# A change to a kernel

A Trainium2 kernel in raw Bass for eight cores. Each change is traced through the code before it is run; then its result is given, and at the end why.

## The inputs

From the reference program:

~~~python
kernel_name = 'mk_cond_seq_d1_seqx_r2_7b0f0c'
~~~

The reference program's inputs, by name, type and shape, before any split over the cores:

~~~text
x: float32 [2, 2048, 512]
cond_1024: float32 [2, 512]
L0_cond_ln1_w: float32 [512]
L0_cond_ln1_b: float32 [512]
L0_cond_ln2_w: float32 [512]
L0_cond_ln2_b: float32 [512]
L0_cond_ada_w: float32 [512, 3072]
L0_cond_ada_b: float32 [3072]
L0_cond_qkv_w: float32 [512, 1536]
L0_cond_qkv_b: float32 [1536]
L0_cond_proj_w: float32 [512, 512]
L0_cond_proj_b: float32 [512]
L0_cond_fc1_w: float32 [512, 2048]
L0_cond_fc1_b: float32 [2048]
L0_cond_fc2_w: float32 [2048, 512]
L0_cond_fc2_b: float32 [512]
~~~

## The kernel

This version passes the check below. Parts that the changes do not touch are left out, as marked.

~~~python
from contextlib import ExitStack
import numpy as np
import concourse.bass as bass
from concourse import mybir
F32 = mybir.dt.float32
F32R = mybir.dt.float32r
ALU = mybir.AluOpType
ACT = mybir.ActivationFunctionType
AX_X = mybir.AxisListType.X
NCORES = 8
P = 128
B, L, D = 2, 2048, 512
H, HD = 16, 32
FF = 4 * D
LN_EPS = 1e-5
KT = D // P
FT = FF // P
PER_ROW = NCORES // B
CH = L // PER_ROW
NCH = L // CH
TT = CH // P
HG = P // HD
NG = H // HG
NKT = L // P
SCALE = 1.0 / float(np.sqrt(np.float32(HD)))
NADA = 6
STACK = 3 * HD
C_COND, C_LN1W, C_LN1B, C_LN2W, C_LN2B = 0, 4, 8, 12, 16
C_ADAB = 20
C_QKVB = C_ADAB + NADA * KT
C_FC1B = C_QKVB + 3 * KT
N_COLS = C_FC1B + FT
OUT = []
# ... lines 34 to 42 left out
U = {item: u for u, item in enumerate(OUT)}
FIRST = [U[("k", c, 0)] for c in range(NCH)] + [len(OUT)]
KQ = [item for item in OUT if item[0] in "kq"]
NBANK = 3
NST = 3
# ... lines 48 to 52 left out
RING = 4
LAG = 2
PAIRS, QUADS = NKT // 2, NKT // 4
LAST = NG - 1
EARLY = 4
def split_terms(a_hi, a_lo, b_hi, b_lo):
    return ((a_hi, b_hi), (a_hi, b_lo), (a_lo, b_hi))
# ... lines 60 to 64 left out
def maxima_in_phase1(u):
    counts = [n for chunk in MX_INSIDE for n in chunk]
    at = sum(counts[:u])
# ... lines 68 to 97 left out
def build(nc, ins, out):
    with ExitStack() as ctx:
        def sb(name, shape, dt=F32):
            return ctx.enter_context(nc.sbuf_tensor(name, shape, dt))
        def sem(name):
            return ctx.enter_context(nc.semaphore(name))
        k_dram = nc.dram_tensor("k_dram", [NG, 2, P, L], F32)
        q_dram = nc.dram_tensor("q_dram", [NG, 2, P, CH], F32)
        rec_dram = nc.dram_tensor("rec_dram", [HG, CH], F32)
        ident = sb("ident", [P, P])
        pick4 = sb("pick4", [P, P])
        ones = sb("ones", [P, HD])
        minus_half = sb("minus_half", [P, 1])
        scrap = sb("scrap", [P, 2])
        cols = sb("cols", [P, N_COLS])
        expc, den, rden, silu = sb("expc", [P, KT]), sb("den", [P, KT]), sb("rden", [P, KT]), sb("silu", [P, KT])
        silu_rep = sb("silu_rep", [P, KT, HD])
# ... lines 115 to 120 stand in the diff
        mrow = sb("mrow", [MXQ, P], F32R)
        den_flat, rec_flat = sb("den_flat", [P, HG * CH // P]), sb("rec_flat", [P, HG * CH // P])
        gates = sb("gates", [P, 2, D])
        W = [P, KT, D]
        full = [STACK + 1, HG, L]
        r = overlay(nc, ctx, "stack_a", [("ks0", full, F32R)],
                    [("wp_raw", W, F32), ("wp_hi", W, F32R), ("a_hi", W, F32R), ("xres", [P, TT, D], F32)],
                    [("wp_lo", W, F32R), ("wp_hi_", W, F32R), ("bp_bc", [P, D], F32)],
# ... lines 129 to 149 stand in the diff
                     + [("aT", [P, NG, CH], F32), ("rec", [P, CH], F32)],
                     [(f"w1_raw{n}", W, F32) for n in (1, 2, 3)] + [("h2_hi", W, F32R)]
                     + [(f"w1_hi{n}", W, F32R) for n in (1, 2, 3)] + [("h2_lo", W, F32R)] + [("a_lo", [P, NG, CH], F32R)],
                     [(f"w1_lo{n}", W, F32R) for n in (1, 2, 3)])
        ks, vs, qs = [r["ks0"], r["ks1"]], r["vs"], [r[f"qs{n}"] for n in range(3)]
        w_raw = [r[f"w{n}_raw"] for n in "kqv"]
        w_hi = [r[f"w{n}_hi"] for n in "kqv"]
# ... lines 157 to 163 stand in the diff
        wp_raw, wp_hi, wp_lo, xres, bp_bc, b2_bc = r["wp_raw"], r["wp_hi"], r["wp_lo"], r["xres"], r["bp_bc"], rec
        w1_raw, w1_hi, w1_lo = ([r[f"w1_{h}{n}"] for n in range(4)] for h in ("raw", "hi", "lo"))
        w2_raw, w2_hi, w2_lo = ([r[f"w2_{h}{n}"] for n in range(4)] for h in ("raw", "hi", "lo"))
# ... lines 167 to 169 left out
        bank = [ctx.enter_context(nc.psum_tensor(f"bank{n}", [P, CH], F32)) for n in range(8)]
        mx_ps, ring_ps = bank[0:3], bank[3:6]
        tr_ps = [b[:, :].rearrange("p (k t) -> p k t", k=KT) for b in bank[6:8]]
        tr_first = tr_ps + [b[:, :].rearrange("p (k t) -> p k t", k=KT) for b in (mx_ps[2], ring_ps[2])]
# ... lines 174 to 179 left out
        w_loaded = [None] + [sem(f"w_loaded{n}") for n in (1, 2)]
        wk_loaded = [sem(f"wk_loaded{n}") for n in range(2)]
        x_loaded = [sem(f"x_loaded{n}") for n in range(2)]
        k_stored = [sem(f"k_stored{n}") for n in range(NG)]
        q_stored = [sem(f"q_stored{n}") for n in range(NG)]
        k_loaded = [[sem(f"k_loaded{g}_{n}") for n in range(NCH)] for g in range(NG)]
        q_loaded = [sem(f"q_loaded{n}") for n in range(NG)]
        ones_copied = sem("ones_copied")
        m_loaded = [sem(f"m_loaded{n}") for n in range(NG)]
        tail_loaded, wp_loaded, b2_loaded = sem("tail_loaded"), sem("wp_loaded"), sem("b2_loaded")
        w1_loaded = [sem(f"w1_loaded{n}") for n in range(4)]
        w2_loaded = [sem(f"w2_loaded{n}") for n in range(4)]
        out_stored = sem("out_stored")
        zeroed, pick_zeroed, consts_set, ident_done, ones_set = sem("zeroed"), sem("pick_zeroed"), sem("consts_set"), sem("ident_done"), sem("ones_set")
# ... lines 194 to 203 stand in the diff
        s_full, exp_done, values_done, sums_done = sem("s_full"), sem("exp_done"), sem("values_done"), sem("sums_done")
        pool_pairs = sem("pool_pairs")
        o_copied, den_copied, rec_done, norm_done = sem("o_copied"), sem("den_copied"), sem("rec_done"), sem("norm_done")
        den_spread, rec_stored, rec_loaded, den_turned, rec_spread, rec_turned = sem("den_spread"), sem("rec_stored"), sem("rec_loaded"), sem("den_turned"), sem("rec_spread"), sem("rec_turned")
        wp_gated, wp_hi_done, wp_lo_done, res_biased = sem("wp_gated"), sem("wp_hi_done"), sem("wp_lo_done"), sem("res_biased")
        w1_hi_done, w1_lo_done = sem("w1_hi_done"), sem("w1_lo_done")
        w2_gated, w2_hi_done, w2_lo_done = sem("w2_gated"), sem("w2_hi_done"), sem("w2_lo_done")
        a_hi_done, a_hi_tiles, a_lo_done = sem("a_hi_done"), sem("a_hi_tiles"), sem("a_lo_done")
        proj_full, x1_done, xm_done, xm_turned, h32m_done = sem("proj_full"), sem("x1_done"), sem("xm_done"), sem("xm_turned"), sem("h32m_done")
        h2_hi_done, h2_done, f_full, g32_done, g_hi_done, g_done = (sem(n) for n in ("h2_hi_done", "h2_done", "f_full", "g32_done", "g_hi_done", "g_done"))
# ... lines 214 to 216 left out
        def stored(n):
            kind, c, g = KQ[n]
# ... lines 219 to 226 left out
        def turn_bank(n):
            return tr_first[n] if n < TT else tr_ps[n % 2]
# ... lines 229 to 242 left out
        def _(sp):
# ... lines 244 to 247 left out
            def load_ada(n):
                sp.dma_start(ada[n][:, :, :], ins["ada_w"][n].rearrange("(k p) n -> p k n", p=P)).then_inc(ada_loaded[n], 16)
            def load_wk(n):
                half = slice(2 * n, 2 * n + 2)
                sp.dma_start(w_raw[0][:, half, :], ins["qkv_w"].rearrange("(k p) n -> p k n", p=P)[:, half, D:2 * D]).then_inc(wk_loaded[n], 16)
            def stage_out(n, u):
                kind, c, g = KQ[n]
                sp.wait_ge(*freed(u))
                dst = k_dram[g, :, :, c * CH:(c + 1) * CH] if kind == "k" else q_dram[g, :, :, :]
# ... lines 257 to 267 left out
            def store_max(s):
                sp.wait_ge(mx_free, turn_use(s) + 1)
                sp.dma_start(qs[s % 3][STACK:STACK + 1, :, :].bitcast(F32).rearrange("o j (q p) -> o (j q) p", p=P),
                             mrow[:, :].bitcast(F32)).then_inc(m_loaded[s], 16)
            def invert(s):
                sp.wait_ge(den_copied, s + 1)
                sp.dma_start(den_flat[:, :], rec[0:P:HD, :].rearrange("j (r q) -> j r q", r=HD)).then_inc(den_spread, 16)
                sp.wait_ge(rec_done, s + 1)
                sp.dma_start(rec_dram[:, :].rearrange("j (r q) -> (j r) q", r=HD), rec_flat[:, :]).then_inc(rec_stored, 16)
                sp.wait_ge(rec_stored, 16 * (s + 1))
# ... lines 278 to 288 stand in the diff
            for n, piece in enumerate((2, 5)):
# ... lines 290 to 295 stand in the diff
                if kind in "kq":
                    stage_out(KQ.index((kind, c, i)), u)
                if late:
                    late()
                    late = None
                if kind == "k" and i == 0:
# ... lines 302 to 307 left out
                if c + 2 < NCH and tile_at(pos) in (4, 8):
                    load_x(2 * (c + 2) + tile_at(pos) // 8)
                if c == 0 and pos == 9:
                    sp.wait_ge(out_full, U[("q", 0, NG - 1)] + 1)
                    load_ada(2)
                    load_ada(3)
                if c == 1 and pos in (8, 11):
                    n = 4 + (pos == 11)
                    sp.wait_ge(out_full, U[("part", 1, n - 2)] + 1)
                    load_ada(n)
# ... lines 318 to 324 stand in the diff
                if s >= 1:
                    invert(s - 1)
                for c in range(NCH):
                    if c == NCH - 1:
                        store_max(s + 1)
                    sp.wait_ge(s_full, HG * (NKT * s + TT * (c + 1)))
# ... lines 331 to 349 left out
            for n in range(1, 4):
                load_w1(n)
                load_w2(n)
                if n == 1:
                    sp.wait_ge(norm_done, LAST + TT)
                    sp.dma_start(b2_bc[:, :], ins["fc2_b"][None, :].to_broadcast([P, D])).then_inc(b2_loaded, 16)
            for k in range(TT):
                sp.wait_ge(out_done, k + 1)
                sp.dma_start(out_v[:, k, :], xres[:, k, :]).then_inc(out_stored, 16)
            sp.wait_ge(out_stored, 16 * TT)
        @block.gpsimd
        def _(pool):
            nc.gpsimd.memset(ident[:, :], 0.0).then_inc(zeroed, 1)
            nc.gpsimd.memset(minus_half[:, :], -0.5).then_inc(consts_set, 1)
            pool.wait_ge(zeroed, 1)
# ... lines 365 to 383 stand in the diff
                    if paired(s, p):
                        for j in range(HG):
                            add_pair(pool, s, p, j)
            for k in range(TT):
# ... lines 388 to 398 stand in the diff
                last.then_inc(sem_, 1)
# ... lines 400 to 406 stand in the diff
            def maximum(s, k):
                c, j, q = k // MXQ, k // TT % HG, k % TT
                if k == 0:
                    pe.wait_ge(q_loaded[s], 48)
                if j == 0 and q == 0:
                    pe.wait_ge(k_loaded[s][c], 48)
# ... lines 413 to 418 stand in the diff
                n = turn_use(s)
                pe.wait_ge(m16_done, s + 1)
                pe.wait_ge(mx_free, n - NBANK + 1)
                nc.tensor.transpose(mx_ps[n % NBANK][0:MXQ, 0:P], m16[:, :], ident[:, :]).then_inc(mx_full, 1)
            def output(u):
                kind, c, i = OUT[u]
                dst = ring_ps[u % NBANK]
                if u >= NBANK:
                    pe.wait_ge(*freed(u - NBANK))
                if kind == "part":
# ... lines 429 to 437 left out
                else:
# ... lines 439 to 446 left out
                    for k in range(KT):
                        h_hi, h_lo = hT_hi[c % 2][:, k, :], hT_lo[c % 2][:, k, :]
                        if kind == "v":
                            tok = slice(i * P, (i + 1) * P)
# ... lines 451 to 454 left out
                        for lhs, rhs in terms:
                            last = nc.tensor.matmul(dst[:, :], lhs, rhs, start=(n == 0), stop=(n == 3 * KT - 1))
                            n += 1
                            if n == 3 * KT:
                                last.then_inc(out_full, 1)
                            if n == first:
                                turn_max(0)
                            while given < len(inner) * (n - first) // (3 * KT - first):
                                maximum(*inner[given])
                                given += 1
# ... lines 465 to 499 stand in the diff
                    transposes(TT * (c + 1) + at // 2)
            def score(s, kt, j):
                n = HG * (NKT * s + kt) + j
                m = n - HG * NKT * LAST
                if m >= 2 * NBANK:
                    pe.wait_ge(exp_done, n - 2 * NBANK + 1)
                elif m >= NBANK:
                    pe.wait_ge(mx_free, turn_use(LAST) + 1)
                elif n < NBANK:
# ... lines 509 to 515 left out
            def values(s, kt):
# ... lines 517 to 519 left out
                for j in range(HG):
                    f = slice(s * P + j * HD, s * P + (j + 1) * HD)
                    last = nc.tensor.matmul(o_ps[j * HD:(j + 1) * HD, :], vs[:, kt, f], prob[kt % RING][:, j, :],
                                            start=(kt == 0), stop=(kt == NKT - 1))
                last.then_inc(values_done, 1)
            def key_sums(s, p, ends):
# ... lines 526 to 528 left out
                for j in range(HG):
                    last = nc.tensor.matmul(den_ps[j * HD:(j + 1) * HD, :], ones[:, :], pair[pair_slot(s, p)][:, j, :],
# ... lines 531 to 533 left out
            def direct_sums(kt):
                if kt == FIRST_DIRECT:
                    pe.wait_ge(den_copied, LAST)
                for j in range(HG):
                    last = nc.tensor.matmul(den_ps[j * HD:(j + 1) * HD, :], ones[:, :], prob[kt % RING][:, j, :],
# ... lines 539 to 546 left out
            def narrow(s, kt):
# ... lines 548 to 555 left out
                for p in range(PAIRS):
# ... lines 557 to 560 left out
                    if s == LAST and p in LAST_PAIRS and LAST_PAIR_AT[p] == kt:
                        key_sums(s, p, False)
            def proj(k, g):
                tok = slice(k * P, (k + 1) * P)
                for n, (lhs, rhs) in enumerate(split_terms(a_hi[:, g, tok], a_lo[:, g, tok], wp_hi[:, g, :], wp_lo[:, g, :])):
                    last = nc.tensor.matmul(proj_ps[k][:, :], lhs, rhs, start=(g == 0 and n == 0), stop=(g == LAST and n == 2))
                return last
            for s in range(NG):
                pe.wait_ge(m_loaded[s], 16)
# ... lines 570 to 576 stand in the diff
                    turning = s + 1 < NG and kt == TURN_AT
                    for j in range(HG):
                        part_j = todo[len(todo) * j // HG:len(todo) * (j + 1) // HG] if not turning else todo if j == HG - 1 else []
# ... lines 580 to 591 left out
            def turn_den():
                pe.wait_ge(den_copied, NG)
                for q in range(TT):
                    last = nc.tensor.transpose(den_turn[:, q, :], rec[:, q * P:(q + 1) * P], ident[:, :])
                last.then_inc(den_turned, 1)
            def turn_rec():
                pe.wait_ge(rec_spread, 1)
                for q in range(TT):
                    last = nc.tensor.transpose(rec_ps[:, q * P:(q + 1) * P], rec[:, q * P:(q + 1) * P], ident[:, :])
# ... lines 601 to 604 left out
            def turn_m(k):
# ... lines 606 to 610 left out
                for j in range(KT):
                    last = nc.tensor.transpose(tr_ps[k % 2][:, j, :], xm[k % 2][:, j * P:(j + 1) * P], ident[:, :])
# ... lines 613 to 616 left out
            def fc1(f, half=None):
                if half is None:
# ... lines 619 to 621 left out
                    tok = slice(0, CH)
                else:
                    tok = slice(half * CH // 2, (half + 1) * CH // 2)
                n, at = f // 4, slice(f % 4 * P, (f % 4 + 1) * P)
                for k in range(KT):
                    for m, (lhs, rhs) in enumerate(split_terms(w1_hi[n][:, k, at], w1_lo[n][:, k, at], h2_hi[:, k, tok], h2_lo[:, k, tok])):
                        last = nc.tensor.matmul(f_bank(f)[:, tok], lhs, rhs, start=(k == 0 and m == 0), stop=(k == KT - 1 and m == 2))
                if half != 0:
                    last.then_inc(f_full, 1)
            def fc2(f):
# ... lines 632 to 637 left out
                for k in range(TT):
                    tok = slice(k * P, (k + 1) * P)
                    for m, (lhs, rhs) in enumerate(split_terms(g_hi[f % 3][:, tok], g_lo[f % 3][:, tok], w2_hi[f // 4][:, f % 4, :], w2_lo[f // 4][:, f % 4, :])):
                        last = nc.tensor.matmul(acc_ps[k][:, :], lhs, rhs, start=(f == 0 and m == 0), stop=(f == FT - 1 and m == 2))
# ... lines 642 to 681 left out
            pe.wait_ge(h2_done, TT)
# ... lines 683 to 686 left out
                fc2(f - EARLY)
            for f in range(FT - EARLY, FT):
# ... lines 689 to 722 stand in the diff
                    n = KQ.index((kind, c, i))
# ... lines 724 to 731 stand in the diff
                elif kind == "part":
                    act.wait_ge(out_full, u + 1)
                    nc.scalar.activation(part[:, i % 2, :], src[:, :], ACT.Copy).then_inc(out_free[u % NBANK], 1)
# ... lines 735 to 741 stand in the diff
                if n >= RING:
                    act.wait_ge(values_done, n - RING + 1)
                    if paired((n - RING) // NKT, (n - RING) % NKT // 2):
                        act.wait_ge(*pair_added((n - RING) // NKT, (n - RING) % NKT // 2, j))
                nc.scalar.activation(prob[kt % RING][:, j, :], score_bank(HG * n + j)[:, :], ACT.Exp, scale=SCALE).then_inc(exp_done, 1)
            def copy_outputs(s):
                act.wait_ge(values_done, NKT * (s + 1))
                nc.scalar.activation(aT[:, s, :], o_ps[:, :], ACT.Copy).then_inc(o_copied, 1)
# ... lines 750 to 759 left out
            for s in range(NG):
                for kt in range(NKT):
# ... lines 762 to 766 left out
                            copy_denominators(s - 1)
            copy_outputs(LAST)
# ... lines 769 to 776 stand in the diff
                    act.wait_ge(values_done, NKT * NG)
                nc.scalar.activation(w2_hi[n][:, :, :], w2_raw[n][:, :, :], ACT.Copy).then_inc(w2_hi_done, 1)
            def upper_m(k):
# ... lines 780 to 782 left out
                for j in range(KT):
                    last = nc.scalar.activation(h32m[k % 2][:, j, :], tr_ps[k % 2][:, j, :], ACT.Identity,
                                                bias=mod_b[:, 1, j:j + 1], scale=mod_w[:, 1, j:j + 1])
# ... lines 786 to 796 left out
            for f in range(FT):
# ... lines 798 to 800 left out
                nc.scalar.activation(g32[f % 2][:, :], f_bank(f)[:, :], ACT.Gelu_apprx_tanh,
                                     bias=cols[:, C_FC1B + f:C_FC1B + f + 1]).then_inc(g32_done, 1)
# ... lines 803 to 807 left out
        def _(dve):
            def tile_stats(n, x, slot):
# ... lines 810 to 814 left out
                nc.vector.tensor_scalar(var_eps[:, slot:slot + 1], mv[:, slot, 1:2], LN_EPS, None, ALU.add).then_inc(eps_done, 1)
            def x_stats(n):
                dve.wait_ge(x_loaded[n // 2 % 2], 16 * (n // 4 + 1))
                tile_stats(n, x_in[n // 2 % 2][:, n % 2, :], n % TT)
            def normalise(n):
                dve.wait_ge(rstd_done, n + 1)
                if n >= 2:
                    dve.wait_ge(turned, n - 1)
# ... lines 823 to 847 stand in the diff
                dve.wait_ge(mx_full, n + 1)
                nc.vector.tensor_reduce(mpart[:, jq, c:c + 1], mx_ps[n % NBANK][:, :], AX_X, ALU.max).then_inc(mx_free, 1)
# ... lines 850 to 860 left out
            for k in range(KT):
                nc.vector.memset(pick4[k * HD:k * HD + 1, :], 1.0).then_inc(pick_done, 1)
            dve.wait_ge(cols_loaded, 16)
            dve.wait_ge(expc_done, 1)
            nc.vector.tensor_scalar(den[:, :], expc[:, :], 1.0, None, ALU.add).then_inc(den_done, 1)
            dve.wait_ge(den_done, 1)
            nc.vector.reciprocal(rden[:, :], den[:, :]).then_inc(rden_done, 1)
            dve.wait_ge(rden_done, 1)
            nc.vector.tensor_tensor(silu[:, :], cols[:, C_COND:C_COND + KT], rden[:, :], ALU.mult).then_inc(silu_done, 1)
# ... lines 870 to 895 stand in the diff
                nxt = TT * (c + 1) + at // 2
                with_tile = c + 1 < NCH and at % 2 == 0
                if with_tile and 0 <= at < 8:
                    x_stats(nxt)
# ... lines 900 to 902 left out
                    maximum(*m)
                if (0, MX - 1) in maxima_in_phase1(u):
# ... lines 905 to 913 stand in the diff
                    if i in (2, 5):
                        dve.wait_ge(bc_loaded, 32)
                        nc.vector.tensor_tensor(gates[:, i // 3, :], src[:, :], gates[:, i // 3, :], ALU.add).then_inc(out_free[b], 1)
                    else:
# ... lines 918 to 930 stand in the diff
            def late_work():
                def gate_wp():
                    dve.wait_ge(wp_loaded, 16)
                    nc.vector.tensor_tensor(wp_raw[:, :, :], wp_raw[:, :, :], gates[:, 0:1, :].to_broadcast([P, KT, D]), ALU.mult).then_inc(wp_gated, 1)
                def gate_bias():
                    dve.wait_ge(tail_loaded, 32)
                    nc.vector.tensor_tensor(bp_bc[:, :], bp_bc[:, :], gates[:, 0, :], ALU.mult).then_inc(res_biased, 1)
# ... lines 938 to 943 left out
                def wp_lower():
                    dve.wait_ge(wp_hi_done, 1)
                    nc.vector.tensor_tensor(wp_lo[:, :, :], wp_raw[:, :, :], wp_hi[:, :, :].bitcast(F32), ALU.subtract).then_inc(wp_lo_done, 1)
                def w1_upper():
                    dve.wait_ge(w1_loaded[0], 16)
                    nc.vector.tensor_copy(w1_hi[0][:, :, :], w1_raw[0][:, :, :]).then_inc(w1_hi_done, 1)
                def w1_lower():
# ... lines 951 to 962 stand in the diff
            late = late_work()
            for s in range(NG):
                for kt in range(NKT):
# ... lines 966 to 970 left out
                    if s >= 1:
                        if kt == RECIP_AT:
                            reciprocals(s - 1)
                        if kt == NORM_AT:
                            dve.wait_ge(rec_loaded, 16 * s)
                            dve.wait_ge(o_copied, s)
                            nc.vector.tensor_tensor(aT[:, s - 1, :], aT[:, s - 1, :], rec[:, :], ALU.mult).then_inc(norm_done, 1)
                    if s == LAST:
                        for work in late.get(kt, ()):
                            work()
            def normalise_a(k):
# ... lines 982 to 990 stand in the diff
                dve.wait_ge(res_biased, 2)
                nc.vector.tensor_tensor(xres[:, k, :], proj_ps[k][:, :], xres[:, k, :], ALU.add).then_inc(x1_done, 1)
                dve.wait_ge(x1_done, k + 1)
                tile_stats(NKT + k, xres[:, k, :], k)
            def normalise_m(k):
                dve.wait_ge(rstd_done, NKT + k + 1)
                if k >= 2:
                    dve.wait_ge(xm_turned, k - 1)
                nc.vector.tensor_scalar(xm[k % 2][:, :], xres[:, k, :], mv[:, k, 0:1], rstd[:, k:k + 1], ALU.subtract, ALU.mult).then_inc(xm_done, 1)
            def split_m(k):
                tok = slice(k * P, (k + 1) * P)
# ... lines 1002 to 1079 left out
def kernel(x, cond_1024, **layer):
# ... lines 1081 to 1087 left out
    for core in range(NCORES):
        b, at = core // PER_ROW, core % PER_ROW * CH
# ... lines 1090 to 1100 left out
~~~

## The check

Each version is built for the chip and then run in the instruction-level simulator with its race detector on. The run must end, and the outputs must be finite and agree with the reference within bounds. A version can fail by a data race, a semaphore race, a deadlock, NaN or inf, wrong values, a read of memory that it has not written, or a refusal by the build. The simulator fills memory that was never written with NaN and refuses most reads of bytes that still belong to an earlier tile.

## Change 1, to the kernel above

~~~diff
--- before.py
+++ after.py
@@ -115,6 +115,7 @@
         mod = sb("mod", [P, 4, KT])
         mod_t = sb("mod_t", [P, 2, KT])
         mod_w, mod_b = sb("mod_w", [P, 2, KT]), sb("mod_b", [P, 2, KT])
+        mod_b_rep, qkv_b = sb("mod_b_rep", [P, KT, HD]), sb("qkv_b", [P, 3 * KT])
         stats, mv = sb("stats", [P, TT, 6]), sb("mv", [P, TT, 2])
         var_eps, rstd = sb("var_eps", [P, TT]), sb("rstd", [P, TT])
         mpart, m16 = sb("mpart", [P, MXQ, NCH]), sb("m16", [P, MXQ])
@@ -129,21 +130,20 @@
                     [(f"g_hi{n}", [P, CH], F32R) for n in range(3)] + [(f"g_lo{n}", [P, CH], F32R) for n in range(3)]
                     + [(f"g32_{n}", [P, CH], F32) for n in range(2)])
         r |= overlay(nc, ctx, "stack_b", [("ks1", full, F32R)],
-                     [("wk_raw", W, F32), ("wk_hi", W, F32R), ("wq_raw", W, F32), ("wq_hi", W, F32R)],
-                     [("wk_lo", W, F32R), ("wk_hi_", W, F32R), ("wq_lo", W, F32R)],
+                     [("wk_lo", W, F32R), ("wk_hi", W, F32R), ("wq_raw", W, F32), ("wq_hi", W, F32R)],
+                     [("wk_sp2", [P, 2, KT, D], F32), ("wq_lo", W, F32R)],
                      [("wk_sp", [P, 2, KT, D], F32), ("ada2", W, F32), ("ada3", W, F32)],
                      [(f"w2_raw{n}", W, F32) for n in range(4)], [(f"w2_lo{n}", W, F32R) for n in range(4)])
         r |= overlay(nc, ctx, "values", [("vs", [P, NKT, D], F32)], [(f"w2_hi{n}", W, F32R) for n in range(4)])
         r |= overlay(nc, ctx, "query_stacks", [(f"qs{n}", [STACK + 1, HG, CH], F32R) for n in range(3)],
                      [("xm0", [P, D], F32), ("xm1", [P, D], F32), ("h32m0", W[:2] + [P], F32), ("h32m1", W[:2] + [P], F32),
                       ("w1_raw0", W, F32), ("w1_hi0", W, F32R)],
-                     [("qs0_sp", W, F32), ("w1_lo0", W, F32R)])
-        tile = [P, KT, P]
+                     [("qs0_sp", W, F32), ("w1_lo0", W, F32R)], [("qs01_sp", [P, 2, KT, D], F32), ("wk_raw", W, F32)])
         r |= overlay(nc, ctx, "work",
                      [("wv_raw", W, F32), ("wv_hi", W, F32R)]
                      + [(f"hT_{h}{n}", W, F32R) for n in range(2) for h in ("hi", "lo")]
                      + [(f"x_in{n}", [P, 2, D], F32) for n in range(2)] + [(f"xn{n}", [P, D], F32) for n in range(2)]
-                     + [(f"h32_{n}", tile, F32) for n in range(2)] + [(f"st{n}", [P, 2, CH], F32R) for n in range(NST)]
+                     + [(f"st{n}", [P, 2, CH], F32R) for n in range(NST)]
                      + [("part", [P, 2, D], F32)],
                      [("wv_lo", W, F32R), ("wv_sp", W, F32), ("hT_sp", W, F32), ("hT_sp2", W, F32), ("ada0", W, F32), ("ada1", W, F32)],
                      [(f"prob{n}", [P, HG, CH], F32) for n in range(RING)] + [(f"pair{n}", [P, HG, CH], F32) for n in range(4)]
@@ -157,7 +157,7 @@
         w_lo = [r[f"w{n}_lo"] for n in "kqv"]
         ada = [r["ada0"], r["ada1"], r["ada2"], r["ada3"], r["ada2"], r["ada3"]]
         hT_hi, hT_lo = [r["hT_hi0"], r["hT_hi1"]], [r["hT_lo0"], r["hT_lo1"]]
-        x_in, xn, h32 = [r["x_in0"], r["x_in1"]], [r["xn0"], r["xn1"]], [r["h32_0"], r["h32_1"]]
+        x_in, xn = [r["x_in0"], r["x_in1"]], [r["xn0"], r["xn1"]]
         st, part = [r[f"st{n}"] for n in range(NST)], r["part"]
         prob, pair = [r[f"prob{n}"] for n in range(RING)], [r[f"pair{n}"] for n in range(4)]
         aT, a_hi, a_lo, rec = r["aT"], r["a_hi"], r["a_lo"], r["rec"]
@@ -194,10 +194,10 @@
         expc_done, den_done, rden_done, silu_done, rep_done, pick_done = (sem(f"{n}_done") for n in ("expc", "den", "rden", "silu", "rep", "pick"))
         part_full, part_done, col_full, col_done = sem("part_full"), sem("part_done"), sem("col_full"), sem("col_done")
         mod_tmp, mod_done = sem("mod_tmp"), sem("mod_done")
-        wk_hi_done = [sem(f"wk_hi_done{n}") for n in range(2)]
-        wk_lo_done, w_hi_done, w_lo_done = (sem(n) for n in ("wk_lo_done", "w_hi_done", "w_lo_done"))
+        wk_hi_done, wk_lo_done, w_hi_done, w_lo_done = (sem(n) for n in ("wk_hi_done", "wk_lo_done", "w_hi_done", "w_lo_done"))
+        b_rep_done, qkv_b_done = sem("b_rep_done"), sem("qkv_b_done")
         stats_done, mv_done, eps_done, rstd_done = sem("stats_done"), sem("mv_done"), sem("eps_done"), sem("rstd_done")
-        xn_done, turned, h32_done, hT_hi_done, hT_done = sem("xn_done"), sem("turned"), sem("h32_done"), sem("hT_hi_done"), sem("hT_done")
+        xn_done, turned, hT_hi_done, hT_done = sem("xn_done"), sem("turned"), sem("hT_hi_done"), sem("hT_done")
         out_full, hi_done = sem("out_full"), sem("hi_done")
         out_free = [sem(f"out_free{n}") for n in range(NBANK)]
         mx_full, mx_free, m16_done = sem("mx_full"), sem("mx_free"), sem("m16_done")
@@ -278,11 +278,11 @@
                 sp.dma_start(rec[:, :], rec_dram[:, None, :].to_broadcast([HG, HD, CH])).then_inc(rec_loaded, 16)
             sp.dma_start(cols[:, :], ins["cols"]).then_inc(cols_loaded, 16)
             load_x(0)
-            load_ada(0)
             load_ada(1)
             load_wk(0)
+            load_wk(1)
             load_x(1)
-            load_wk(1)
+            load_ada(0)
             for n in (1, 2):
                 at = (n - 1) * 2 * D
                 sp.dma_start(w_raw[n][:, :, :], ins["qkv_w"].rearrange("(k p) n -> p k n", p=P)[:, :, at:at + D]).then_inc(w_loaded[n], 16)
@@ -290,6 +290,9 @@
                 sp.dma_start(gates[:, n, :], ins["ada_b"][None, piece * D:(piece + 1) * D].to_broadcast([P, D])).then_inc(bc_loaded, 16)
             load_x(2)
             load_x(3)
+            sp.wait_ge(consts_set, 2)
+            for n in range(2):
+                sp.dma_start(ks[0][STACK:STACK + 1, 2 * n:2 * n + 2, :].bitcast(F32).rearrange("o j (q p) -> o (j q) p", p=HD), ones[:, :]).then_inc(ones_set, 16)
             late = None
             for u, (kind, c, i) in enumerate(OUT):
                 pos = u - FIRST[c]
@@ -318,7 +321,7 @@
             sp.wait_ge(out_full, U[("k", NCH - 1, NG - 1)] + 1)
             for c in range(NCH):
                 load_k(1, c)
-            sp.wait_ge(ones_set, 1)
+            sp.wait_ge(ones_set, 32)
             sp.dma_start(ks[1][STACK:STACK + 1, :, :].bitcast(F32), ks[0][STACK:STACK + 1, :, :].bitcast(F32)).then_inc(ones_copied, 16)
             store_max(0)
             for s in range(2):
@@ -365,19 +368,11 @@
             nc.gpsimd.affine_select(out=ident[:, :], in_=ident[:, :], compare_op=ALU.not_equal, fill=1.0, base=0,
                                     pattern=[[-1, P]], channel_multiplier=1).then_inc(ident_done, 1)
             nc.gpsimd.memset(ones[:, :], 1.0).then_inc(consts_set, 1)
-            pool.wait_ge(consts_set, 2)
-            nc.gpsimd.memset(ks[0][STACK:STACK + 1, :, :].bitcast(F32), 1.0).then_inc(ones_set, 1)
-            pool.wait_ge(ones_set, 1)
             def rstds(n, slot):
                 pool.wait_ge(eps_done, n + 1)
                 nc.gpsimd.tensor_tensor(rstd[:, slot:slot + 1], var_eps[:, slot:slot + 1], minus_half[:, :], ALU.pow).then_inc(rstd_done, 1)
             pool.wait_ge(consts_set, 1)
-            for k in (0, 2):
-                rstds(k, k)
-                rstds(k + 1, k + 1)
-                pool.wait_ge(wk_hi_done[k // 2], 1)
-                nc.gpsimd.tensor_tensor(w_lo[0][:, k:k + 2, :], w_raw[0][:, k:k + 2, :], w_hi[0][:, k:k + 2, :].bitcast(F32), ALU.subtract).then_inc(wk_lo_done, 1)
-            for n in range(TT, NKT):
+            for n in range(NKT):
                 rstds(n, n % TT)
             for s in range(NG):
                 for p in range(PAIRS):
@@ -388,11 +383,13 @@
                 rstds(NKT + k, k)
         @block.tensor
         def _(pe):
+            def row_parts(dst, vec, mat, sem_):
+                for k in range(KT):
+                    last = nc.tensor.matmul(dst[k * HD:(k + 1) * HD, :], vec[:, k, :], mat[:, k, :], start=True, stop=True)
+                last.then_inc(sem_, 1)
             def partials(dst, n, sem_):
                 pe.wait_ge(ada_loaded[n], 16)
-                for k in range(KT):
-                    last = nc.tensor.matmul(dst[k * HD:(k + 1) * HD, :], silu_rep[:, k, :], ada[n][:, k, :], start=True, stop=True)
-                last.then_inc(sem_, 1)
+                row_parts(dst, silu_rep, ada[n], sem_)
             def columns(dst, n, sem_):
                 for m in range(KT):
                     last = nc.tensor.matmul(dst[:, m:m + 1], part[:, n % 2, m * P:(m + 1) * P], pick4[:, 0:1], start=True, stop=True)
@@ -400,7 +397,7 @@
             def transposes(n):
                 pe.wait_ge(xn_done, n + 1)
                 if n >= TT:
-                    pe.wait_ge(h32_done, n - 1)
+                    pe.wait_ge(hT_done, n - 1)
                 for j in range(KT):
                     last = nc.tensor.transpose(turn_bank(n)[:, j, :], xn[n % 2][:, j * P:(j + 1) * P], ident[:, :])
                 last.then_inc(turned, 1)
@@ -413,6 +410,8 @@
                 n = max_use(s, k)
                 if n >= NBANK:
                     pe.wait_ge(mx_free, n - NBANK + 1)
+                elif n == 1:
+                    pe.wait_ge(qkv_b_done, 3)
                 nc.tensor.matmul(mx_ps[n % NBANK][:, :], qs[s % 3][0:STACK, j, q * P:(q + 1) * P],
                                  ks[s % 2][0:STACK, j, c * CH:(c + 1) * CH], start=True, stop=True).then_inc(mx_full, 1)
             def turn_max(s):
@@ -465,35 +464,62 @@
                     return
                 for m in maxima_in_phase1(u):
                     maximum(*m)
+            def early_ada(at, n):
+                if at >= 1:
+                    pe.wait_ge(part_done, at)
+                partials(mx_ps[0], n, part_full)
+            def early_bias(at, n):
+                pe.wait_ge(part_done, at)
+                pe.wait_ge(b_rep_done, 1)
+                if n >= 1:
+                    pe.wait_ge(w_loaded[n], 16)
+                row_parts(mx_ps[0], mod_b_rep, w_raw[n], part_full)
+            def early_columns(at):
+                pe.wait_ge(part_done, at + 1)
+                if at in (1, 2):
+                    pe.wait_ge(col_done, at)
+                elif at >= 3:
+                    pe.wait_ge(qkv_b_done, at - 2)
+                columns(mx_ps[1], at, col_full)
             pe.wait_ge(ident_done, 1)
             transposes(0)
             transposes(1)
             pe.wait_ge(rep_done, KT)
-            for n in range(2):
-                partials(mx_ps[n], n, part_full)
-            for n in range(2):
-                pe.wait_ge(part_done, n + 1)
-                pe.wait_ge(pick_done, KT)
-                columns(ring_ps[n], n, col_full)
-            def first_outputs(u, half):
-                pe.wait_ge(hT_done, 2 * half + 2)
+            early_ada(0, 1)
+            pe.wait_ge(pick_done, KT)
+            early_columns(0)
+            def first_terms(u, half, k):
                 tok, f = slice(half * CH // 2, (half + 1) * CH // 2), slice(u * P, (u + 1) * P)
-                for k in range(KT):
-                    if half == 0 and u == 0 and k % 2 == 0:
-                        pe.wait_ge(wk_lo_done, k // 2 + 1)
-                    for n, (lhs, rhs) in enumerate(split_terms(w_hi[0][:, k, f], w_lo[0][:, k, f], hT_hi[0][:, k, tok], hT_lo[0][:, k, tok])):
-                        last = nc.tensor.matmul(ring_ps[u][:, tok], lhs, rhs, start=(k == 0 and n == 0), stop=(k == KT - 1 and n == 2))
-                if half == 1:
-                    last.then_inc(out_full, 1)
+                for n, (lhs, rhs) in enumerate(split_terms(w_hi[0][:, k, f], w_lo[0][:, k, f], hT_hi[0][:, k, tok], hT_lo[0][:, k, tok])):
+                    last = nc.tensor.matmul(ring_ps[u][:, tok], lhs, rhs, start=(k == 0 and n == 0), stop=(k == KT - 1 and n == 2))
+                return last
+            pe.wait_ge(hT_done, 2)
+            for k in range(KT):
+                pe.wait_ge(wk_lo_done, k + 1)
+                for u in range(2):
+                    first_terms(u, 0, k)
+            early_ada(1, 0)
             transposes(2)
             transposes(3)
-            first_outputs(0, 0)
-            first_outputs(1, 0)
+            early_columns(1)
+            pe.wait_ge(hT_done, TT)
             for u in range(2):
-                first_outputs(u, 1)
+                for k in range(KT):
+                    last = first_terms(u, 1, k)
+                last.then_inc(out_full, 1)
+                if u == 0:
+                    early_bias(2, 0)
+            early_columns(2)
+            early_bias(3, 1)
             for u, (kind, c, i) in enumerate(OUT):
                 if u >= 2:
                     output(u)
+                if u == 2:
+                    early_columns(3)
+                if u == 3:
+                    early_bias(4, 2)
+                if u == 4:
+                    early_columns(4)
                 pos = u - FIRST[c]
                 at = tile_at(pos)
                 if c + 1 < NCH and at in (1, 3, 5, 7):
@@ -570,7 +596,7 @@
                 if s == 1:
                     pe.wait_ge(ones_copied, 16)
                 if s == 0:
-                    pe.wait_ge(ones_set, 1)
+                    pe.wait_ge(ones_set, 32)
                     pe.wait_ge(consts_set, 2)
                 for kt in range(NKT):
                     todo = maxima_in_step(s, kt)
@@ -689,34 +715,38 @@
                 fc2(f)
         @block.scalar
         def _(act):
-            def modulate(n):
-                act.wait_ge(mod_done, 2)
+            def upper_h(n):
+                c, tok = n // TT, slice(n % TT * P, (n % TT + 1) * P)
                 act.wait_ge(turned, n + 1)
-                if n >= 2:
-                    act.wait_ge(hT_done, n - 1)
-                for j in range(KT):
-                    last = nc.scalar.activation(h32[n % 2][:, j, :], turn_bank(n)[:, j, :], ACT.Identity,
-                                                bias=mod_b[:, 0, j:j + 1], scale=mod_w[:, 0, j:j + 1])
-                last.then_inc(h32_done, 1)
+                if n % TT == 0 and c >= 1:
+                    act.wait_ge(out_full, max(FIRST[c - 1], 1))
+                nc.scalar.activation(hT_hi[c % 2][:, :, tok], turn_bank(n)[:, :, :], ACT.Copy).then_inc(hT_hi_done, 1)
+            def copy_part(at):
+                act.wait_ge(part_full, at + 1)
+                if at >= 2:
+                    act.wait_ge(col_full, at - 1)
+                nc.scalar.activation(part[:, at % 2, :], mx_ps[0][:, :], ACT.Copy).then_inc(part_done, 1)
             act.wait_ge(cols_loaded, 16)
             nc.scalar.activation(expc[:, :], cols[:, C_COND:C_COND + KT], ACT.Exp, scale=-1.0).then_inc(expc_done, 1)
-            for n in range(2):
-                act.wait_ge(part_full, n + 1)
-                nc.scalar.activation(part[:, n, :], mx_ps[n][:, :], ACT.Copy).then_inc(part_done, 1)
             def upper(n):
                 act.wait_ge(w_loaded[n], 16)
-                nc.scalar.activation(w_hi[n][:, :, :], w_raw[n][:, :, :], ACT.Copy).then_inc(w_hi_done, 1)
-            def upper_k(n):
-                act.wait_ge(wk_loaded[n], 16)
-                nc.scalar.activation(w_hi[0][:, 2 * n:2 * n + 2, :], w_raw[0][:, 2 * n:2 * n + 2, :], ACT.Copy).then_inc(wk_hi_done[n], 1)
-            upper_k(0)
-            modulate(0)
-            modulate(1)
-            upper_k(1)
-            modulate(2)
-            modulate(3)
+                act.wait_ge(mod_done, 1)
+                for k in range(KT):
+                    nc.scalar.activation(w_hi[n][:, k, :], w_raw[n][:, k, :], ACT.Identity, scale=mod_w[:, 0, k:k + 1]).then_inc(w_hi_done, 1)
+            def upper_k():
+                act.wait_ge(mod_done, 1)
+                for k in range(KT):
+                    act.wait_ge(wk_loaded[k // 2], 16)
+                    nc.scalar.activation(w_hi[0][:, k, :], w_raw[0][:, k, :], ACT.Identity, scale=mod_w[:, 0, k:k + 1]).then_inc(wk_hi_done, 1)
+            upper_h(0)
+            upper_h(1)
+            copy_part(0)
+            upper_k()
+            copy_part(1)
+            upper_h(2)
+            upper_h(3)
             upper(1)
-            upper(2)
+            copy_part(2)
             for u, (kind, c, i) in enumerate(OUT):
                 src = ring_ps[u % NBANK]
                 if kind in "kq":
@@ -724,8 +754,9 @@
                     act.wait_ge(out_full, u + 1)
                     if n >= NST:
                         act.wait_ge(*stored(n - NST))
-                    at = C_QKVB + (KT if kind == "k" else 0) + i
-                    nc.scalar.activation(st[n % NST][:, 0, :], src[:, :], ACT.Identity, bias=cols[:, at:at + 1]).then_inc(hi_done, 1)
+                    act.wait_ge(qkv_b_done, 1 if kind == "k" else 2)
+                    at = (KT if kind == "k" else 0) + i
+                    nc.scalar.activation(st[n % NST][:, 0, :], src[:, :], ACT.Identity, bias=qkv_b[:, at:at + 1]).then_inc(hi_done, 1)
                 elif kind == "v":
                     act.wait_ge(out_full, u + 1)
                     nc.scalar.activation(vs[:, TT * c + i, :], src[:, :], ACT.Copy).then_inc(out_free[u % NBANK], 1)
@@ -735,7 +766,13 @@
                 pos = u - FIRST[c]
                 at = tile_at(pos)
                 if c + 1 < NCH and at in (1, 3, 5, 7):
-                    modulate(TT * (c + 1) + at // 2)
+                    upper_h(TT * (c + 1) + at // 2)
+                if u == 1:
+                    copy_part(3)
+                if u == 2:
+                    upper(2)
+                if u == 3:
+                    copy_part(4)
             def exponential(s, kt, j):
                 n = NKT * s + kt
                 act.wait_ge(s_full, HG * n + j + 1)
@@ -769,8 +806,9 @@
             copy_denominators(LAST)
             def upper_a(k):
                 act.wait_ge(norm_done, LAST + k + 1)
-                tok, at = slice(k * P, (k + 1) * P), C_QKVB + 2 * KT + LAST
-                nc.scalar.activation(a_hi[:, LAST, tok], aT[:, LAST, tok], ACT.Identity, bias=cols[:, at:at + 1]).then_inc(a_hi_tiles, 1)
+                act.wait_ge(qkv_b_done, 3)
+                tok, at = slice(k * P, (k + 1) * P), 2 * KT + LAST
+                nc.scalar.activation(a_hi[:, LAST, tok], aT[:, LAST, tok], ACT.Identity, bias=qkv_b[:, at:at + 1]).then_inc(a_hi_tiles, 1)
             def upper2(n):
                 act.wait_ge(w2_gated, n + 1)
                 if n == 0:
@@ -823,25 +861,30 @@
                 slot = n % TT
                 nc.vector.tensor_scalar(xn[n % 2][:, :], x_in[n // 2 % 2][:, n % 2, :], mv[:, slot, 0:1], rstd[:, slot:slot + 1],
                                         ALU.subtract, ALU.mult).then_inc(xn_done, 1)
-            def split_h(n):
+            def lower_h(n):
                 c, tok = n // TT, slice(n % TT * P, (n % TT + 1) * P)
-                dve.wait_ge(h32_done, n + 1)
-                if n % TT == 0 and c >= 1:
-                    dve.wait_ge(out_full, max(FIRST[max(c - 1, 0)], 1))
-                nc.vector.tensor_copy(hT_hi[c % 2][:, :, tok], h32[n % 2][:, :, :]).then_inc(hT_hi_done, 1)
                 dve.wait_ge(hT_hi_done, n + 1)
-                nc.vector.tensor_tensor(hT_lo[c % 2][:, :, tok], h32[n % 2][:, :, :], hT_hi[c % 2][:, :, tok].bitcast(F32),
+                nc.vector.tensor_tensor(hT_lo[c % 2][:, :, tok], turn_bank(n)[:, :, :], hT_hi[c % 2][:, :, tok].bitcast(F32),
                                         ALU.subtract).then_inc(hT_done, 1)
             def lower(n):
-                dve.wait_ge(w_hi_done, n)
-                nc.vector.tensor_tensor(w_lo[n][:, :, :], w_raw[n][:, :, :], w_hi[n][:, :, :].bitcast(F32), ALU.subtract).then_inc(w_lo_done, 1)
-            def modulation(n):
-                lw, lb = ((C_LN1W, C_LN1B), (C_LN2W, C_LN2B))[n]
-                scale, shift = mod[:, 2 * n + 1, :], mod[:, 2 * n, :]
-                nc.vector.scalar_tensor_tensor(mod_w[:, n, :], scale, 1.0, cols[:, lw:lw + KT], ALU.add, ALU.mult).then_inc(mod_done, 1)
-                nc.vector.scalar_tensor_tensor(mod_t[:, n, :], scale, 1.0, cols[:, lb:lb + KT], ALU.add, ALU.mult).then_inc(mod_tmp, 1)
+                dve.wait_ge(part_full, n + 3)
+                for k in range(KT):
+                    dve.wait_ge(w_hi_done, KT * (n - 1) + k + 1)
+                    last = nc.vector.scalar_tensor_tensor(w_lo[n][:, k, :], w_raw[n][:, k, :], mod_w[:, 0, k:k + 1], w_hi[n][:, k, :].bitcast(F32),
+                                                          ALU.mult, ALU.subtract)
+                last.then_inc(w_lo_done, 1)
+            def lower_k(k):
+                dve.wait_ge(wk_hi_done, k + 1)
+                nc.vector.scalar_tensor_tensor(w_lo[0][:, k, :], w_raw[0][:, k, :], mod_w[:, 0, k:k + 1], w_hi[0][:, k, :].bitcast(F32),
+                                               ALU.mult, ALU.subtract).then_inc(wk_lo_done, 1)
+            def modulation_scale(n):
+                lw = (C_LN1W, C_LN2W)[n]
+                nc.vector.scalar_tensor_tensor(mod_w[:, n, :], mod[:, 2 * n + 1, :], 1.0, cols[:, lw:lw + KT], ALU.add, ALU.mult).then_inc(mod_done, 1)
+            def modulation_shift(n):
+                lb = (C_LN1B, C_LN2B)[n]
+                nc.vector.scalar_tensor_tensor(mod_t[:, n, :], mod[:, 2 * n + 1, :], 1.0, cols[:, lb:lb + KT], ALU.add, ALU.mult).then_inc(mod_tmp, 1)
                 dve.wait_ge(mod_tmp, n + 1)
-                nc.vector.tensor_tensor(mod_b[:, n, :], mod_t[:, n, :], shift, ALU.add).then_inc(mod_done, 1)
+                nc.vector.tensor_tensor(mod_b[:, n, :], mod_t[:, n, :], mod[:, 2 * n, :], ALU.add).then_inc(mod_done, 1)
             def maximum(s, k):
                 n = max_use(s, k)
                 c, jq = k // MXQ, k % MXQ
@@ -870,26 +913,37 @@
             dve.wait_ge(silu_done, 1)
             for k in range(KT):
                 nc.vector.tensor_copy(silu_rep[:, k, :], silu[:, k:k + 1].to_broadcast([P, HD])).then_inc(rep_done, 1)
-            def modulation_column(n):
-                dve.wait_ge(col_full, n + 1)
-                nc.vector.tensor_tensor(mod[:, n, :], ring_ps[n][:, 0:KT], cols[:, C_ADAB + n * KT:C_ADAB + (n + 1) * KT], ALU.add).then_inc(col_done, 1)
-                if n == 1:
-                    dve.wait_ge(col_done, 2)
-                    modulation(0)
+            def modulation_column(at, n):
+                dve.wait_ge(col_full, at + 1)
+                nc.vector.tensor_tensor(mod[:, n, :], mx_ps[1][:, 0:KT], cols[:, C_ADAB + n * KT:C_ADAB + (n + 1) * KT], ALU.add).then_inc(col_done, 1)
+                dve.wait_ge(col_done, at + 1)
+            def bias_column(at, n):
+                dve.wait_ge(col_full, at + 1)
+                nc.vector.tensor_tensor(qkv_b[:, n * KT:(n + 1) * KT], mx_ps[1][:, 0:KT], cols[:, C_QKVB + n * KT:C_QKVB + (n + 1) * KT], ALU.add).then_inc(qkv_b_done, 1)
             x_stats(0)
             x_stats(1)
             normalise(0)
             normalise(1)
-            modulation_column(0)
-            modulation_column(1)
+            lower_h(0)
+            lower_h(1)
+            modulation_column(0, 1)
+            modulation_scale(0)
+            dve.wait_ge(mod_done, 1)
+            lower_k(0)
+            lower_k(1)
             x_stats(2)
+            lower_k(2)
             x_stats(3)
+            lower_k(3)
             normalise(2)
-            split_h(0)
             normalise(3)
-            split_h(1)
-            split_h(2)
-            split_h(3)
+            lower_h(2)
+            lower_h(3)
+            modulation_column(1, 0)
+            modulation_shift(0)
+            dve.wait_ge(mod_done, 2)
+            nc.vector.tensor_copy(mod_b_rep[:, :, :], mod_b[:, 0, :].rearrange("p (k o) -> p k o", o=1).to_broadcast([P, KT, HD])).then_inc(b_rep_done, 1)
+            bias_column(2, 1)
             for u, (kind, c, i) in enumerate(OUT):
                 pos, src, b = u - FIRST[c], ring_ps[u % NBANK], u % NBANK
                 at = tile_at(pos)
@@ -905,9 +959,9 @@
                     combine(0)
                 if kind in "kq":
                     n = KQ.index((kind, c, i))
-                    col = C_QKVB + (KT if kind == "k" else 0) + i
+                    col = (KT if kind == "k" else 0) + i
                     dve.wait_ge(hi_done, n + 1)
-                    nc.vector.scalar_tensor_tensor(st[n % NST][:, 1, :], src[:, :], cols[:, col:col + 1], st[n % NST][:, 0, :].bitcast(F32),
+                    nc.vector.scalar_tensor_tensor(st[n % NST][:, 1, :], src[:, :], qkv_b[:, col:col + 1], st[n % NST][:, 0, :].bitcast(F32),
                                                    ALU.add, ALU.subtract).then_inc(out_free[b], 1)
                 elif kind == "sum":
                     dve.wait_ge(out_full, u + 1)
@@ -918,13 +972,16 @@
                         nc.vector.tensor_tensor(mod[:, i - 1, :], src[:, 0:KT], cols[:, C_ADAB + i * KT:C_ADAB + (i + 1) * KT], ALU.add).then_inc(out_free[b], 1)
                     if i == 4:
                         dve.wait_ge(*freed(u))
-                        modulation(1)
+                        modulation_scale(1)
+                        modulation_shift(1)
                 if with_tile and 0 <= at < 8:
                     normalise(nxt)
                 if with_tile and at in (2, 4, 6, 8):
-                    split_h(nxt - 1)
+                    lower_h(nxt - 1)
                 if c == 0 and pos in (1, 4):
                     lower(1 + pos // 4)
+                if c == 0 and pos in (2, 5):
+                    bias_column(3 + pos // 4, 2 * (pos // 4))
             def reciprocals(s):
                 dve.wait_ge(den_spread, 16 * (s + 1))
                 nc.vector.reciprocal(rec_flat[:, :], den_flat[:, :]).then_inc(rec_done, 1)
@@ -951,12 +1008,13 @@
                     dve.wait_ge(w1_hi_done, 1)
                     nc.vector.tensor_tensor(w1_lo[0][:, :, :], w1_raw[0][:, :, :], w1_hi[0][:, :, :].bitcast(F32), ALU.subtract).then_inc(w1_lo_done, 1)
                 def split_a(g):
-                    at = C_QKVB + 2 * KT + g
+                    at = 2 * KT + g
                     dve.wait_ge(norm_done, g + 1)
                     dve.wait_ge(res_biased, 2)
-                    nc.vector.tensor_scalar(a_hi[:, g, :], aT[:, g, :], cols[:, at:at + 1], None, ALU.add).then_inc(a_hi_done, 1)
+                    dve.wait_ge(qkv_b_done, 3)
+                    nc.vector.tensor_scalar(a_hi[:, g, :], aT[:, g, :], qkv_b[:, at:at + 1], None, ALU.add).then_inc(a_hi_done, 1)
                     dve.wait_ge(a_hi_done, g + 1)
-                    nc.vector.scalar_tensor_tensor(a_lo[:, g, :], aT[:, g, :], cols[:, at:at + 1], a_hi[:, g, :].bitcast(F32),
+                    nc.vector.scalar_tensor_tensor(a_lo[:, g, :], aT[:, g, :], qkv_b[:, at:at + 1], a_hi[:, g, :].bitcast(F32),
                                                    ALU.add, ALU.subtract).then_inc(a_lo_done, 1)
                 return {4: [gate_wp, wp_upper, wp_lower], 5: [gate_bias, add_bias], 6: [w1_upper], 9: [w1_lower, lambda: split_a(0)],
                         14: [lambda: split_a(1)], 15: [lambda: split_a(2)]}
@@ -982,9 +1040,9 @@
                 tok = slice(k * P, (k + 1) * P)
                 nc.vector.tensor_tensor(aT[:, LAST, tok], aT[:, LAST, tok], rec_ps[:, tok], ALU.mult).then_inc(norm_done, 1)
             def lower_a(k):
-                tok, at = slice(k * P, (k + 1) * P), C_QKVB + 2 * KT + LAST
+                tok, at = slice(k * P, (k + 1) * P), 2 * KT + LAST
                 dve.wait_ge(a_hi_tiles, k + 1)
-                nc.vector.scalar_tensor_tensor(a_lo[:, LAST, tok], aT[:, LAST, tok], cols[:, at:at + 1], a_hi[:, LAST, tok].bitcast(F32),
+                nc.vector.scalar_tensor_tensor(a_lo[:, LAST, tok], aT[:, LAST, tok], qkv_b[:, at:at + 1], a_hi[:, LAST, tok].bitcast(F32),
                                                ALU.add, ALU.subtract).then_inc(a_lo_done, 1)
             def residual(k):
                 dve.wait_ge(proj_full, k + 1)
~~~

### Trace

1. Hunks in the diff's order.
- New tensors `mod_b_rep` [128,4,32] and `qkv_b` [128,12].
- `stack_b`: `wk_lo` at 0 K, `wk_hi` at 8 K, `wq_raw` and `wq_lo` at 16 K, `wq_hi` at 24 K.
- `query_stacks`: `wk_raw` at 16 K, over `qs2`.
- `work`: `h32` goes, so `st` and `part` move down 4 KiB.
- Semaphores: `wk_hi_done` becomes one, `b_rep_done` and `qkv_b_done` appear, `h32_done` goes.
- SP: loads reordered; the ones row of `ks[0]` comes by two DMAs, with waits of 32.
- Pool: that memset and `wk_lo` go.
- PE: early sequence on `mx_ps[0]`/`mx_ps[1]`, and `maximum` waits at n=1.
- ACT: `upper_h`, `copy_part`, scaled `upper`/`upper_k`.
- DVE: `lower_h`, scaled `lower`, bias columns, split modulation, `qkv_b` in place of `cols`.

2. Arithmetic. Before, h = xn·w + b. Now hT holds xn, the weights carry `scale=mod_w[:, 0, k:k + 1]`, and W^T b joins the bias. `lower` gives raw·mod_w − hi, the correct remainder. `w_raw` 0,1,2 are k,q,v. `early_bias(2,0)` feeds `bias_column(2, 1)`, columns 4..7 (k). `early_bias(3,1)` feeds, at pos 2, `bias_column(3, 0)` (q). `early_bias(4,2)` feeds, at pos 5, `bias_column(4, 2)` (v). Readers use KT+i, i and 2*KT+g. `columns` sums the four rows picked by `pick4`, as needed. The indices agree.

3. Does the early bank rotation overwrite an unread result? `mx_ps[0]` is written for at=0..4, each from at=1 after `part_done >= at`, the count after `copy_part(at-1)`. `mx_ps[1]` is rewritten at at=1,2 after `col_done` 1,2, and at at=3,4 after `qkv_b_done` 1,2. Each count matches the preceding DVE read. `part[at % 2]` is rewritten at at=2,3,4 after `col_full` 1,2,3, which are the columns matmuls of at−2. Both directions close.

4. Does phase-1 `maximum` meet those banks too soon? At n=0, PE has already waited `part_done >= 5` in `early_columns(4)`, provided maxima come after u=4; they need stored and loaded q outputs. At n=1 the line `pe.wait_ge(qkv_b_done, 3)` covers the last read of `mx_ps[1]`. Bank `mx_ps[2]` held transpose 2, and `pe.wait_ge(hT_done, TT)` covers it. `ring_ps[2]` held transpose 3 and has the same cover before `output(2)`.

5. Start flags: half 0 of `ring_ps[0]` and `ring_ps[1]` finishes k=0..3 before half 1 issues start. The PSUM page says start clears the bits and not the data, so the finished half survives. The interleaved u are in different banks.

6. Deadlock walk. PE: transposes 0,1, ada 1, columns 0 (needs `copy_part(0)`), `hT_done` 2, `wk_lo_done` 1..4. ACT: `upper_h` 0,1, `copy_part(0)`, then `upper_k`, which needs `mod_done` 1. DVE: `lower_h` 0,1, column, scale, all fed by items already issued. Next PE does ada 0, transposes 2,3 (`xn_done` 4 follows `lower_k(3)`), columns 1 (`copy_part(1)` follows `upper_k`), and `hT_done` 4 (`upper_h(2)` and `(3)` follow). `early_bias(2,0)` needs `b_rep_done`, after columns 1. Columns 2 needs `copy_part(2)`, after `upper(1)`, which needs only a load and `mod_done`. No cycle so far.

7. Loop trips. ACT u=0 needs `out_full` 1 and `qkv_b_done` 1, which follows columns 2. DVE u=1 runs `lower(1)` with `part_full` 4 and `w_hi_done` 1..4, both available. ACT u=1 runs `copy_part(3)`. PE u=2 outputs, then columns 3 needs `part_done` 4. DVE pos 2 gives `qkv_b_done` 2. PE u=3 gives `part_full` 5; ACT u=2 has run `upper(2)` (`w_hi_done` 8), ACT u=3 `copy_part(4)`. PE u=4 does columns 4; DVE pos 4 does `lower(2)`, pos 5 gives 3. A q output at u=4 needs count 2 only. The chain ends.

8. In-place weights. `wq_lo` covers `wq_raw` and `wv_lo` covers `wv_raw`, while PE now reads the raw forms. `dve.wait_ge(part_full, n + 3)` gives 4 for q and 5 for v, exactly those matmuls. `wk_lo` no longer covers `wk_raw`. `mod_w` is written before `dve.wait_ge(mod_done, 1)`, so the VectorE page's stale-scalar warning is met.

9. `wk_raw` over `qs2`: its last reader is `early_bias(2,0)`, before `out_full` 2 in PE order. Loads of `qs2` must follow stored q outputs, which PE produces later; the loading lines are left out, but their wait on `q_stored` gives the order.

10. `hT` reuse. `upper_h(4)` writes `hT_hi1`, which lies over `ada0`, after `out_full >= 1`. `early_ada(1, 0)` precedes that increment in PE order. `lower_h(4)` writes `hT_lo1` over `ada1`, read earlier still. For c=2 the wait is FIRST[1], the end of chunk 0. `transposes(n)` waits `hT_done >= n-1`, which covers both ACT and DVE reads of n−2, since DVE follows ACT there.

11. Ones row. Each DMA copies 128·32 = 4096 elements into 2·2048. SP waits `consts_set` 2 first, and the readers wait 32, the full total of both. Of `ks[0]`, only rows 0..95 are loaded elsewhere. Pool's remaining wait of 1 is met by `minus_half`, its first memset in order that raises `consts_set`, before `ones`.

12. Moved memory. `work` offsets are now st0 60–64 K, st1 64–68, st2 68–72, part 72–76. `pair3` is 56–64, `aT` 64–72, `rec` 72–74. So `pair3` now covers st0, where it covered `h32` before. Could a store from st0 still be reading? With 16 k and 4 q items, n=18 is the last st0 user, likely ("k",3,2). The `pair3` write follows exps, scores and `m_loaded[0]`. No printed line makes that path wait on the group-2 store's own semaphore, yet the load and storing helpers are left out. `aT` already covered st0 and st1 in the passing layout, but it is written later. This stays the open risk.

13. `rec` against `part`: the last `part` readers are PE matmuls in phase 1, long before `copy_denominators(0)`. OUT's own `part` writes come after PE's `early_columns(4)`, because their matmuls come later in PE order and ACT waits `out_full`.

14. Legality and space: [P,1] fp32 scale pointers on ACT, at most one PSUM tensor input in each DVE operation, its SBUF inputs all starting in quadrant 0, fp32 matmul operands of matching dtype. Space falls by 4 KiB and grows by 560 bytes. `mod_done` ends at 4 as before.

15. Weighing: the counts, banks and arithmetic close on the printed lines. The riskiest new access is PE reading raw weights that DVE overwrites in place, closed by `dve.wait_ge(part_full, n + 3)`. The residual doubt is st0 under `pair3`, a possible data race whose deciding lines are unseen. The forecast is a pass.

Verdict before the run: it passes the check (chance of passing: 69 in 100).

### Result

The version passed the check. It also gave the right result on a Trainium2 chip.

## Why change 1 passed

A near version deadlocked:

~~~text
DeadlockException: Deadlock detected!
simulate(): machine quiescent with 39 timeline(s) still parked — deadlock:
  core 0 I-289: parked on SemWait { wait: SyncWait { sync_type: semaphore, id: 184, ant_name: Some("eps_done"), wait_mode: sem_ge_imm, wait_value: Some(6), wait_reg: None }, receive_overhead_ns: 35 }
  core 0 I-3452: parked on SemWait { wait: SyncWait { sync_type: semaphore, id: 187, ant_name: Some("turned"), wait_mode: sem_ge_imm, wait_value: Some(5), wait_reg: None }, receive_overhead_ns: 4 }
[cut]
~~~

From that version to this one:

~~~diff
--- before.py
+++ after.py
@@ -411,4 +411,6 @@
                 if n >= NBANK:
                     pe.wait_ge(mx_free, n - NBANK + 1)
+                elif n == 1:
+                    pe.wait_ge(qkv_b_done, 3)
                 nc.tensor.matmul(mx_ps[n % NBANK][:, :], qs[s % 3][0:STACK, j, q * P:(q + 1) * P],
                                  ks[s % 2][0:STACK, j, c * CH:(c + 1) * CH], start=True, stop=True).then_inc(mx_full, 1)
@@ -475,6 +477,8 @@
             def early_columns(at):
                 pe.wait_ge(part_done, at + 1)
-                if at >= 1:
+                if at in (1, 2):
                     pe.wait_ge(col_done, at)
+                elif at >= 3:
+                    pe.wait_ge(qkv_b_done, at - 2)
                 columns(mx_ps[1], at, col_full)
             pe.wait_ge(ident_done, 1)
@@ -593,5 +597,5 @@
                     pe.wait_ge(ones_copied, 16)
                 if s == 0:
-                    pe.wait_ge(ones_set, 1)
+                    pe.wait_ge(ones_set, 32)
                     pe.wait_ge(consts_set, 2)
                 for kt in range(NKT):
~~~

The place most easily broken is the fourth write of `mx_ps[1]` (at=3, its third rewrite), whose earlier values are read by two kinds of consumer. `modulation_column` increments `col_done` and is called twice, with `(0, 1)` and `(1, 0)`, so that count ends at 2. The later values are read by `bias_column`, which increments `qkv_b_done`. The correct lines are `if at in (1, 2):` with `col_done`, then `elif at >= 3:` with `pe.wait_ge(qkv_b_done, at - 2)`. These need 1 at at=3 and 2 at at=4, met by `bias_column(2, 1)` and the pos 2 call.

The near version used `if at >= 1:` with `pe.wait_ge(col_done, at)`. In `early_columns(3)`, at u=2, it asks for 3 and PE stops. The effect shows at the fifth transpose group: `transposes(4)` never runs, so ACT's `upper_h(4)` parks on `turned` 5, as I-3452 shows. DVE likely stops at pos 2 on `col_full` 4, so the statistics of tile 5 never come and Pool's `rstds(5)` parks on `eps_done` 6, as I-289 shows. The PE and DVE waits themselves are not in the part of the message printed. The rule comes from the code: a wait may not ask for more increments than are issued.

The trace in hindsight. The forecast was right. Steps 3, 6 and 7 decided it: they matched each `mx_ps[1]` rewrite to its actual reader and walked the chain as far as `qkv_b_done` 3. Step 4 rested on unseen item order (`after u=4`), as did step 7 (`A q output at u=4`) and step 13. Step 9 rested on unseen loading lines, and step 12 left the reuse of st0 under `pair3` open. The race detector reported nothing there, which settles that doubt for the simulator. The chip run gave the right result but does not by itself prove an ordering.

To carry over. When several uses of one PSUM bank are released by different consumers, count every increment of the semaphore each reuse waits on, and check that it belongs to the previous reader and can reach the required value.
